# A change to a kernel

A Trainium2 kernel in raw Bass. Each change is traced through the code before it is run; then its result is given, and at the end why.

## The inputs

From the reference program:

~~~python
kernel_name = 'mk_hybrid_d2_jaxref_r8_eb51c3'
~~~

The reference program's inputs, by name, type and shape:

~~~text
L0_attn_a_x: float32 [4, 1024, 128]
L0_attn_a_Wq: float32 [128, 128]
L0_attn_a_Wk: float32 [128, 128]
L0_attn_a_Wv: float32 [128, 128]
L0_attn_b_Wq: float32 [128, 128]
L0_attn_b_Wk: float32 [128, 128]
L0_attn_b_Wv: float32 [128, 128]
L0_attn_b_Wff: float32 [128, 128]
L0_attn_b_bff: float32 [128]
L0_ffn_router_prob: float32 [4, 256, 4]
L0_ffn_norm_w: float32 [128]
L0_ffn_norm_b: float32 [128]
L0_ffn_q_w: float32 [128, 128]
L0_ffn_q_b: float32 [128]
L0_ffn_k_w: float32 [128, 128]
L0_ffn_k_b: float32 [128]
L0_ffn_v_w: float32 [128, 128]
L0_ffn_v_b: float32 [128]
L0_ffn_o_w: float32 [128, 128]
L0_ffn_o_b: float32 [128]
L1_attn_a_Wq: float32 [128, 1024]
L1_attn_a_bq: float32 [1024]
L1_attn_a_Wk: float32 [128, 1024]
L1_attn_a_bk: float32 [1024]
L1_attn_a_Wv: float32 [128, 1024]
L1_attn_a_bv: float32 [1024]
L1_attn_a_Wproj: float32 [1024, 128]
L1_attn_a_bproj: float32 [128]
L1_attn_a_wq_feat: float32 [64, 32]
L1_attn_a_wk_feat: float32 [64, 32]
L1_attn_b_Wq: float32 [128, 128]
L1_attn_b_Wk: float32 [128, 128]
L1_attn_b_Wv: float32 [128, 128]
L1_attn_b_Wg1: float32 [128, 16]
L1_attn_b_Wg2: float32 [16, 128]
L1_attn_b_bg2: float32 [128]
L1_attn_b_Wg: float32 [128, 128]
L1_attn_b_g_norm_w: float32 [8]
L1_attn_b_Wo: float32 [128, 128]
L1_ffn_router_ln_scale: float32 [128]
L1_ffn_router_ln_bias: float32 [128]
L1_ffn_router_w: float32 [8, 128]
L1_ffn_router_b: float32 [8]
L1_ffn_expert_ln_scale: float32 [8, 128]
L1_ffn_expert_ln_bias: float32 [8, 128]
L1_ffn_w1: float32 [8, 512, 128]
L1_ffn_b1: float32 [8, 512]
L1_ffn_w2: float32 [8, 128, 512]
L1_ffn_b2: float32 [8, 128]
~~~

## The kernel

This version passes the check below. Parts that the changes do not touch are left out, as marked.

~~~python
from contextlib import ExitStack
import concourse.bass as bass
from concourse import mybir
F32 = mybir.dt.float32
F32R = mybir.dt.float32r
BF16 = mybir.dt.bfloat16
ALU = mybir.AluOpType
ACT = mybir.ActivationFunctionType
AX = mybir.AxisListType.X
P = 128
D = 128
B = 4
T = 1024
TILES = T // P
NT = B * TILES
BANK = 512
# ... lines 17 to 25 left out
        self.bank = ctx.enter_context(nc.psum_tensor("banks", [P, 8, BANK], F32))
# ... lines 27 to 32 left out
def wait_past(engine, semaphore, value):
    if not (isinstance(value, int) and value <= 0):
        engine.wait_ge(semaphore, value)
# ... lines 36 to 40 left out
def load_stage(core, x_dram):
    nc = core.nc
    core.stage = "load"
    x_in, filled, shaped = core.sem("x_in"), core.sem("filled"), core.sem("shaped")
    with nc.Block() as block:
        @block.sync
        def _(sp):
            for b in range(B):
                sp.dma_start(core.x[:, b * TILES:(b + 1) * TILES, :],
                             x_dram[b].rearrange("(i p) d -> p i d", p=P)).then_inc(x_in, 16)
            sp.wait_ge(x_in, 16 * B)
# ... lines 52 to 62 left out
def store_stage(core, out_dram):
    nc = core.nc
    core.stage = "store"
    stored = core.sem("stored")
    with nc.Block() as block:
        @block.sync
        def _(sp):
            for b in range(B):
                sp.dma_start(out_dram[b].rearrange("(i p) d -> p i d", p=P),
                             core.x[:, b * TILES:(b + 1) * TILES, :]).then_inc(stored, 16)
            sp.wait_ge(stored, 16 * B)
class LayerNorm:
    STEPS = 2 * TILES
    def __init__(self, core, ctx, name="ln"):
        self.core = core
# ... lines 78 to 85 left out
        before = it * self.STEPS
# ... lines 87 to 96 left out
def causal_stage(core, wq_t, wk_t, wv_t):
    nc, x, bank = core.nc, core.x, core.bank
    core.stage = "causal"
# ... lines 100 to 104 left out
    scored, masked, maxed, shifted, probs = s_("scored"), s_("masked"), s_("maxed"), s_("shifted"), s_("probs")
    p_turned, pt_copied, mixed, inverted, added = (
        s_("p_turned"), s_("pt_copied"), s_("mixed"), s_("inverted"), s_("added"))
# ... lines 108 to 110 left out
    with ExitStack() as ctx:
        sb = lambda name, shape, dtype=F32: core.sbuf(ctx, name, shape, dtype)
# ... lines 113 to 121 left out
        with nc.Block() as block:
# ... lines 123 to 128 left out
            def _(pool):
# ... lines 130 to 133 left out
                with pool.Fori(0, B) as it:
                    ln.rstd_of(pool, it)
            @block.vector
            def _(dve):
# ... lines 138 to 146 left out
                def turn(it, first, last_turn):
# ... lines 148 to 152 left out
                    def row_max(qt):
# ... lines 154 to 159 left out
                        dve.tensor_reduce(top[:, qt:qt + 1], row, AX, ALU.max).then_inc(maxed, 1)
                        dve.wait_ge(maxed, it * TILES + (qt + 1))
# ... lines 162 to 170 left out
                    def finish(qt):
                        dve.wait_ge(probs, it * TILES + (qt + 1))
                        dve.reciprocal(inverse[:, qt:qt + 1], total[:, qt:qt + 1]).then_inc(inverted, 1)
                        dve.wait_ge(inverted, it * TILES + (qt + 1))
                        dve.wait_ge(mixed, it * TILES + (qt + 1))
# ... lines 176 to 191 left out
                turns(dve, B, turn)
            @block.scalar
            def _(act):
                with act.Fori(0, B) as it:
# ... lines 196 to 205 left out
                    for qt in range(TILES):
# ... lines 207 to 212 left out
                        act.activation(p[:, qt % 2, 0:(qt + 1) * P], row, ACT.Exp, bias=shift[:, qt:qt + 1],
                                       scale=scale, accum_out=total[:, qt:qt + 1]).then_inc(probs, 1)
            @block.tensor
            def _(pe):
                pe.wait_ge(w_in, 48)
                with pe.Fori(0, B) as it:
# ... lines 219 to 236 left out
                    def scores(qt):
                        s = 2 * (qt % 2)
                        if qt >= 2:
                            pe.wait_ge(probs, it * TILES + (qt - 1))
                        for lo in range(0, (qt + 1) * P, BANK):
                            n = min(BANK, (qt + 1) * P - lo)
                            last = pe.matmul(bank[:, s + lo // BANK, 0:n], q_t[:, qt * P:(qt + 1) * P],
                                             k_t[:, lo:lo + n], start=True, stop=True)
                        last.then_inc(scored, 1)
                    def turn_probs(qt):
                        pe.wait_ge(probs, it * TILES + (qt + 1))
                        for n, (q, g) in enumerate(groups):
                            if q != qt:
                                continue
                            if n >= 2:
                                pe.wait_ge(pt_copied, it * NG + (n - 1))
                            for kt in range(4 * g, min(4 * g + 4, qt + 1)):
                                last = pe.transpose(bank[:, 4 + n % 2, (kt - 4 * g) * P:(kt - 4 * g + 1) * P],
                                                    p[:, qt % 2, kt * P:(kt + 1) * P], core.ident[:])
                            last.then_inc(p_turned, 1)
                    def mix_values(qt):
                        if qt >= 2:
                            pe.wait_ge(added, it * TILES + (qt - 1))
                        for kt in range(qt + 1):
                            if kt % 4 == 0:
                                n = groups.index((qt, kt // 4))
                                pe.wait_ge(pt_copied, it * NG + (n + 1))
                            last = pe.matmul(bank[:, 6 + qt % 2, 0:D], p_t[:, qt % 2, kt * P:(kt + 1) * P],
                                             v[:, kt, :], start=(kt == 0), stop=(kt == qt))
                        last.then_inc(mixed, 1)
                    scores(0)
                    for qt in range(TILES):
                        if qt + 1 < TILES:
                            scores(qt + 1)
                        if qt:
                            mix_values(qt - 1)
                        turn_probs(qt)
                    mix_values(TILES - 1)
class Heads:
    GROUP = 4
    def __init__(self, core, ctx, name, heads, kind):
        nc = core.nc
        self.core, self.name, self.heads, self.kind = core, name, heads, kind
        self.width = D // heads
        self.groups = heads // self.GROUP
        self.total = B * self.groups
        self.pairs = [2, 1] if kind == F32R else [3, 2, 1]
        self.parts = len(self.pairs)
# ... lines 285 to 289 left out
        shape = [self.total, self.slabs, self.per_tile, self.parts, self.width, T]
# ... lines 291 to 293 left out
        core.stage = name
        self.values = core.sbuf(ctx, "values", [P, self.total, TILES, self.GROUP * 32])
        self.mixed = core.sbuf(ctx, "mixed", [P, self.total, TILES, self.gw])
# ... lines 297 to 301 left out
        self.parts_out = core.sem("parts_out")
        self.v_in = [core.sem("v_in0"), core.sem("v_in1")]
        self.LOADS = self.per_tile * (self.parts + sum(self.pairs))
    def plain(self, ap):
        return ap.bitcast(F32) if self.kind == F32R else ap
    def rows_of(self, j, extra=0):
        base = j % self.per_tile * self.span
        return slice(base, base + self.rows + extra), j // self.per_tile
    def load(self, sp, n, k):
        for h in range(self.per_tile):
            at = h * self.span
            for a, count in enumerate(self.pairs):
                end = at + count * self.width
                src = self.k_parts[bass.ds(n, 1), :, h, 0:count].rearrange("o s c e t -> (c e) (o s) t")
                sp.dma_start(self.plain(self.k_stack[at:end, k]), src).then_inc(self.qk_in[k], 16)
                src = self.q_parts[bass.ds(n, 1), :, h, a].rearrange("o s e t -> e (o s) t")
                for c in range(count):
                    rows = slice(at + c * self.width, at + (c + 1) * self.width)
                    sp.dma_start(self.plain(self.q_stack[rows, k]), src).then_inc(self.qk_in[k], 16)
                at = end
        sp.dma_start(self.v[:, k], self.values[:, bass.ds(n, 1)].rearrange("p o i c -> p (o i) c")).then_inc(
            self.v_in[k], 16)
# ... lines 324 to 327 left out
def project_stage(core, hd, w, masked):
    nc, x, bank = core.nc, core.x, core.bank
    core.stage = hd.name + "_p"
# ... lines 331 to 335 left out
    cut, ones_set, parts_out = s_("cut"), s_("ones_set"), hd.parts_out
    chunks = T // BANK
    NW = len(w) - 1
    with ExitStack() as ctx:
        sb = lambda name, shape, dtype=F32: core.sbuf(ctx, name, shape, dtype)
# ... lines 341 to 343 left out
        if masked:
# ... lines 345 to 348 left out
            first = sb("first", [P, TILES, D])
# ... lines 350 to 352 left out
        rest = sb("rest", [P, 2, T]) if hd.parts == 3 else None
        parts = [sb("q_cut", [P, hd.parts, T], hd.kind), sb("k_cut", [P, hd.parts, T], hd.kind)]
        CUTS = 2 * hd.parts - 2
        with nc.Block() as block:
            @block.sync
            def _(sp):
# ... lines 359 to 367 left out
                def store(it):
                    for n, dram in enumerate((hd.q_parts, hd.k_parts)):
                        sp.wait_ge(cut, (it * 2 + (n + 1)) * CUTS)
                        for part in range(hd.parts):
                            dst = dram[bass.ds(it * hd.groups, hd.groups), :, :, part].rearrange(
                                "g s h e t -> (g s h) e t")
                            sp.dma_start(dst, hd.plain(parts[n][:, part, :])).then_inc(parts_out, 16)
                store(0)
                sp.wait_ge(ones_set, 1)
                sp.wait_ge(parts_out, 32 * hd.parts)
# ... lines 378 to 380 left out
                with sp.Fori(1, B) as it:
                    store(it)
            @block.gpsimd
            def _(pool):
# ... lines 385 to 398 left out
                def residuals(it):
                    pool.wait_ge(normed, (it + 1) * TILES * (2 if masked else 1))
                    for i in range(TILES):
                        row = tile_at(x, it * TILES + i)
                        if masked:
                            pool.tensor_tensor(row, row, first[:, i, :], ALU.add).then_inc(residual, 1)
# ... lines 405 to 424 left out
                with pool.Fori(1, B - 1) as it:
                    residuals(it)
                    factors(it + 1)
                residuals(B - 1)
                pool.wait_ge(residual, B * TILES * (2 if masked else 1))
            @block.vector
            def _(dve):
                def normalise(it):
# ... lines 433 to 442 left out
                    if masked:
                        for i in range(TILES):
                            dve.tensor_scalar(first[:, i, :], tile_at(x, it * TILES + i), ln.moments[:, i, 0:1],
                                              ln.rstd[:, i:i + 1], ALU.subtract, ALU.mult).then_inc(normed, 1)
                def cut_parts(it, n, whole):
                    done = (it * 2 + n) * CUTS
                    dve.wait_ge(qk_copied, it * 4 + 2 * (n + 1))
                    wait_past(dve, parts_out, it * 32 * hd.parts)
                    dve.tensor_copy(parts[n][:, 0, :], whole[:]).then_inc(cut, 1)
                    dve.wait_ge(cut, done + 1)
                    if hd.parts == 2:
                        dve.tensor_tensor(parts[n][:, 1, :], whole[:], hd.plain(parts[n][:, 0, :]),
                                          ALU.subtract).then_inc(cut, 1)
                        return
                    dve.tensor_tensor(rest[:, n, :], whole[:], parts[n][:, 0, :], ALU.subtract).then_inc(cut, 1)
                    dve.wait_ge(cut, done + 2)
                    dve.tensor_copy(parts[n][:, 1, :], rest[:, n, :]).then_inc(cut, 1)
                    dve.wait_ge(cut, done + 3)
                    dve.tensor_tensor(parts[n][:, 2, :], rest[:, n, :], parts[n][:, 1, :],
# ... lines 462 to 482 left out
                        ln.moments_of(dve, it + 1)
                    cut_parts(it, 0, q_t)
                    if not last_turn:
                        normalise(it + 1)
                    cut_parts(it, 1, k_t)
                    if first_turn:
                        dve.wait_ge(w_in, 16 * NW)
                        dve.wait_ge(v_set, 2)
                    store_values(it)
                turns(dve, B, turn)
            @block.scalar
            def _(act):
                act.wait_ge(w_in, 16 * NW)
                with act.Fori(0, B) as it:
                    act.wait_ge(projected, it * 6)
                    for c in range(chunks):
                        act.wait_ge(turned, it * chunks + (c + 1))
                        dst = h_t[:, c * BANK:(c + 1) * BANK]
                        if masked:
                            act.activation(dst, bank[:, c, :], ACT.Identity, bias=norm_b[:],
                                           scale=norm_w[:]).then_inc(ht_copied, 1)
                        else:
                            act.activation(dst, bank[:, c, :], ACT.Copy).then_inc(ht_copied, 1)
                    act.wait_ge(cut, it * 2 * CUTS)
                    for n, whole in enumerate((q_t, k_t)):
                        for c in range(chunks):
                            act.wait_ge(projected, it * 6 + (2 * n + c + 1))
                            dst = whole[:, c * BANK:(c + 1) * BANK]
                            if masked:
                                act.activation(dst, bank[:, 2 + 2 * n + c, :], ACT.Identity,
                                               bias=(q_bias, k_bias)[n][:]).then_inc(qk_copied, 1)
                            else:
                                act.activation(dst, bank[:, 2 + 2 * n + c, :], ACT.Copy).then_inc(qk_copied, 1)
            @block.tensor
            def _(pe):
                pe.wait_ge(w_in, 16 * NW)
                with pe.Fori(0, B) as it:
                    for c in range(chunks):
                        if masked:
                            pe.wait_ge(normed, it * 2 * TILES + 4 * (c + 1))
                        else:
                            pe.wait_ge(normed, it * TILES + 4 * (c + 1))
                        for i in range(4):
                            last = pe.transpose(bank[:, c, i * P:(i + 1) * P], h[:, 4 * c + i, :], core.ident[:])
                        last.then_inc(turned, 1)
                    pe.wait_ge(ht_copied, it * chunks + chunks)
                    pe.wait_ge(qk_copied, it * 4)
                    for n, weight in enumerate((wq, wk)):
                        for c in range(chunks):
                            for lo, hi, m in experts(masked, 4 * c, 4 * c + 4):
                                last = pe.matmul(bank[:, 2 + 2 * n + c, (lo - 4 * c) * P:(hi - 4 * c) * P],
                                                 weight[0:m, :], h_t[0:m, lo * P:hi * P], start=True, stop=True)
                            last.then_inc(projected, 1)
                    pe.wait_ge(v_copied, it * 2 * hd.groups)
                    for c in range(2):
                        for lo, hi, m in experts(masked, 4 * c, 4 * c + 4):
                            for t in range(lo, hi):
                                last = pe.matmul(bank[:, 6 + c, (t - 4 * c) * P:(t - 4 * c + 1) * P],
                                                 h_t[0:m, t * P:(t + 1) * P], wv[0:m, :], start=True, stop=True)
                        last.then_inc(projected, 1)
def attend_stage(core, hd):
    nc, bank = core.nc, core.bank
    core.stage = hd.name + "_a"
    s_ = core.sem
    G, W, T2 = hd.GROUP, hd.width, T // 2
    scale = float(D) ** -0.5
    LOADS, qk_in, v_in = hd.LOADS, hd.qk_in, hd.v_in
    q_stack, k_stack, v = hd.q_stack, hd.k_stack, hd.v
    scored, maxed, top_made, high_made, shifts_made = (
        s_("scored"), s_("maxed"), s_("top_made"), s_("high_made"), s_("shifts_made"))
    shift_turned, shift_copied, shift_in = s_("shift_turned"), s_("shift_copied"), s_("shift_in")
    shifted, probs, mixed, mix_copied, mix_turned, inverted, written = (
        s_("shifted"), s_("probs"), s_("mixed"), s_("mix_copied"), s_("mix_turned"), s_("inverted"), s_("written"))
    RING, ITEMS, PAIRS = 3, 32, 16
    ST, MIX = 4, 7
    UNITS = 2 * hd.total
    SHIFT_LOADS = 2 * hd.per_tile * 16
    def place(u, m):
        return (17 * u + (8 if m < 2 else 9) + m) % 2 * 2
    def special_place(u):
# ... lines 563 to 575 stand in the diff
                def shift_load(u, ui):
                    k, qc = ui % 4 // 2, ui % 2
                    sp.wait_ge(shift_copied, u + 1)
                    for part in range(2):
                        for h in range(hd.per_tile):
                            row = h * hd.span + hd.rows + part
                            heads = slice(part * G + h, part * G + G, hd.per_tile)
                            sp.dma_start(hd.plain(q_stack[row:row + 1, k, :, qc * T2:(qc + 1) * T2]),
                                         hd.plain(shift_rows[heads, qc, :])).then_inc(shift_in, 16)
                shift_load(0, 0)
                sp.wait_ge(hd.parts_out, 32 * hd.parts * B)
                def turn(it, first, last):
                    for ui in range(4):
                        u, k = it * 4 + ui, ui // 2
                        if ui % 2 == 0 and not (first and k == 0) and not (last and k == 1):
                            sp.wait_ge(mixed, u * TILES)
                            hd.load(sp, it * 2 + k + 1, (k + 1) % 2)
                        if not (last and ui == 3):
                            shift_load(u + 1, ui + 1)
                turns(sp, hd.total // 2, turn)
            @block.vector
            def _(dve):
                def maximum(u, ui, m):
                    a, i, half, at = m // 8, m // 2 % 4, m % 2, place(ui, m)
                    dve.wait_ge(scored, u * PAIRS + (m + 1))
                    dve.tensor_reduce(halves[:, half, i, 2 * a:2 * a + 2], bank[:, at:at + 2, :], AX, ALU.max).then_inc(maxed, 1)
                def shifts(u):
                    dve.wait_ge(maxed, (u + 1) * PAIRS)
                    dve.wait_ge(shift_turned, u)
                    dve.tensor_tensor(top[:], halves[:, 0], halves[:, 1], ALU.max).then_inc(top_made, 1)
                    dve.wait_ge(top_made, u + 1)
                    dve.tensor_scalar(shift[:, :, 0, :], top[:], -1.0, None, ALU.mult).then_inc(high_made, 1)
                    dve.wait_ge(high_made, u + 1)
                    dve.scalar_tensor_tensor(shift[:, :, 1, :], top[:], -1.0, shift[:, :, 0, :], ALU.mult,
                                             ALU.subtract).then_inc(shifts_made, 1)
                def write_mixed(u, ui, it, at):
                    rows = bank[:, at, :].rearrange("p (i j r) -> p i j r", i=4, j=G)
                    dve.wait_ge(mix_turned, u + 1)
                    wait_past(dve, written, u)
                    dve.reciprocal(inverse[:], rows[:, :, :, W]).then_inc(inverted, 1)
                    dve.wait_ge(inverted, u + 1)
                    dst = hd.mixed[:, bass.ds(it * 2 + ui // 2, 1), ui % 2 * 4:ui % 2 * 4 + 4, :].rearrange(
                        "p o i (j e) -> p (o i) j e", e=W)
                    dve.tensor_tensor(dst, rows[:, :, :, 0:W], inverse[:].unsqueeze(3).broadcast_to([P, 4, G, W]),
                                      ALU.mult).then_inc(written, 1)
                for m in range(PAIRS):
                    maximum(0, 0, m)
                shifts(0)
                for m in range(PAIRS // 2):
                    maximum(1, 1, m)
                def turn(it, first, last):
                    for ui in range(4):
                        u = it * 4 + ui
                        for kt in range(TILES):
                            for m in range(2 * kt, 2 * kt + 2):
                                if kt < 4 and not (last and ui == 3):
                                    maximum(u + 1, ui + 1, m + PAIRS // 2)
                                if kt >= 4 and not (last and ui >= 2):
                                    maximum(u + 2, ui + 2, m - PAIRS // 2)
                            if kt == 3 and not (last and ui == 3):
                                shifts(u + 1)
                            if kt == 4 and not (first and ui == 0):
                                write_mixed(u - 1, (ui - 1) % 4, it if ui else it - 1, special_place(ui))
                turns(dve, hd.total // 2, turn)
                write_mixed(UNITS - 1, 3, hd.total // 2 - 1, special_place(4))
            @block.scalar
            def _(act):
                def exponential(u, kt, j):
# ... lines 644 to 651 stand in the diff
                    if not (isinstance(u, int) and u < 2):
                        act.wait_ge(shift_in, (u - 1) * SHIFT_LOADS)
                    act.activation(shift_rows[:, ui % 2, :], bank[0:8, at + 1, :], ACT.Copy).then_inc(shift_copied, 1)
                def copy_mix(u):
                    act.wait_ge(mixed, (u + 1) * TILES)
                    if not (isinstance(u, int) and u < 1):
# ... lines 658 to 663 stand in the diff
                        for kt in range(TILES):
                            for j in range(G):
                                exponential(u, kt, j)
                                if kt == 0 and j == 3 and not (first and ui == 0):
                                    copy_mix(u - 1)
                                if kt == 5 and j == 1 and not (last and ui == 3):
                                    copy_shifts(u + 1, ui + 1, special_place(ui))
                turns(act, hd.total // 2, turn)
                copy_mix(UNITS - 1)
            @block.tensor
            def _(pe):
                def scores(u, ui, m, k, qc):
                    a, i, half = m // 8, m // 2 % 4, m % 2
                    at, q_at = place(ui, m), qc * T2 + i * P
                    if m == 3:
                        if not (isinstance(u, int) and u < 1):
                            pe.wait_ge(shift_copied, u)
                        if not (isinstance(u, int) and u < 3):
                            pe.wait_ge(written, u - 2)
                        if isinstance(u, int) and u < 1:
                            pe.wait_ge(maxed, 2)
                    else:
                        wait_past(pe, maxed, u * PAIRS + (m if m == 2 else m - 1))
                    for h in range(2):
                        rows, slab = hd.rows_of(2 * a + h)
                        last = pe.matmul(bank[:, at + h, :], q_stack[rows, k, slab, q_at:q_at + P],
                                         k_stack[rows, k, slab, half * BANK:(half + 1) * BANK], start=True, stop=True)
                    last.then_inc(scored, 1)
                def turn_shifts(u, at):
                    pe.wait_ge(shifts_made, u + 1)
                    for i in range(4):
                        last = pe.matmul(bank[0:8, at + 1, i * P:(i + 1) * P],
                                         shift[:, i].rearrange("p c j -> p (c j)"),
                                         core.ident_bf[:], start=True, stop=True)
                    last.then_inc(shift_turned, 1)
                def turn_mix(u, at):
                    pe.wait_ge(mix_copied, u + 1)
                    for i in range(4):
                        last = pe.transpose(bank[:, at, i * P:(i + 1) * P], mix[:, i * P:(i + 1) * P], core.ident[:])
                    last.then_inc(mix_turned, 1)
                def shifted_scores(u, kt, k, qc, j):
                    n = 4 * kt + j
                    wait_for_bank(u, n)
                    rows, slab = hd.rows_of(j, 2)
                    pe.matmul(bank[:, ST + n % RING, :], k_stack[rows, k, slab, kt * P:(kt + 1) * P],
                              q_stack[rows, k, slab, qc * T2:(qc + 1) * T2], start=True, stop=True).then_inc(shifted, 1)
# ... lines 710 to 721 stand in the diff
                for m in range(2):
                    scores(1, 1, m, 0, 1)
                pe.wait_ge(maxed, PAIRS + 1)
                turn_shifts(0, special_place(-1))
                for m in range(2, PAIRS // 2):
                    scores(1, 1, m, 0, 1)
                pe.wait_ge(shift_in, SHIFT_LOADS)
                for j in range(RING):
                    shifted_scores(0, 0, 0, 0, j)
                def turn(it, first, last):
                    for ui in range(4):
                        u, k, qc = it * 4 + ui, ui // 2, ui % 2
                        for kt in range(TILES):
                            s = u * TILES + kt
                            end = last and ui == 3
                            if kt == 4 and qc == 0 and not (last and k == 1):
# ... lines 738 to 747 stand in the diff
                                        shifted_scores(u, n // 4, k, qc, n % 4)
                                    elif not end:
# ... lines 750 to 771 stand in the diff
def turns(engine, count, turn):
    turn(0, True, False)
    with engine.Fori(1, count - 1) as it:
        turn(it, False, False)
    turn(count - 1, False, True)
def output_stage(core, hd, masked):
    nc, x, bank = core.nc, core.x, core.bank
    core.stage = hd.name + "_o"
    s_ = core.sem
    wo = hd.wo
    staged, turned, copied, projected, added = (
        s_("staged"), s_("turned"), s_("copied"), s_("projected"), s_("added"))
    with ExitStack() as ctx:
        sb = lambda name, shape, dtype=F32: core.sbuf(ctx, name, shape, dtype)
        m_, m_t = sb("m", [P, TILES, D]), sb("m_t", [P, T])
        with nc.Block() as block:
            @block.vector
            def _(dve):
                with dve.Fori(0, B) as it:
                    dve.wait_ge(turned, it * 2)
                    for g in range(hd.groups):
                        src = hd.mixed[:, bass.ds(it * hd.groups + g, 1)].rearrange("p o i c -> p (o i) c")
                        dve.tensor_copy(m_[:, :, g * hd.gw:(g + 1) * hd.gw], src).then_inc(staged, 1)
                    for c in range(2):
                        dve.wait_ge(projected, it * 2 + (c + 1))
                        for lo, hi, m in experts(masked, 4 * c, 4 * c + 4):
                            row = x[:, bass.ds(it * TILES + lo, hi - lo), 0:m]
                            src = bank[:, 4 + c, (lo - 4 * c) * P:(hi - 4 * c) * P].rearrange(
                                "p (i d) -> p i d", d=D)[:, :, 0:m]
                            dve.tensor_tensor(row, row, src, ALU.add).then_inc(added, 1)
            @block.scalar
            def _(act):
                with act.Fori(0, B) as it:
                    for c in range(2):
                        act.wait_ge(turned, it * 2 + (c + 1))
                        act.wait_ge(projected, it * 2)
                        act.activation(m_t[:, c * BANK:(c + 1) * BANK], bank[:, c, :], ACT.Copy).then_inc(copied, 1)
            @block.tensor
            def _(pe):
                pe.wait_ge(hd.wo_in, 16)
                with pe.Fori(0, B) as it:
                    pe.wait_ge(staged, (it + 1) * hd.groups)
                    for c in range(2):
                        for i in range(4):
                            last = pe.transpose(bank[:, c, i * P:(i + 1) * P], m_[:, 4 * c + i, :], core.ident[:])
                        last.then_inc(turned, 1)
                    pe.wait_ge(added, it * len(experts(masked, 0, TILES)) * (1 if masked else 2))
                    for c in range(2):
                        pe.wait_ge(copied, it * 2 + (c + 1))
                        for lo, hi, m in experts(masked, 4 * c, 4 * c + 4):
                            for t in range(lo, hi):
                                last = pe.matmul(bank[:, 4 + c, (t - 4 * c) * P:(t - 4 * c) * P + m],
                                                 m_t[0:m, t * P:(t + 1) * P], wo[0:m, 0:m], start=True, stop=True)
                        last.then_inc(projected, 1)
def heads_layer(core, name, heads, w, masked, kind):
    with ExitStack() as ctx:
        hd = Heads(core, ctx, name, heads, kind)
        project_stage(core, hd, w, masked)
        attend_stage(core, hd)
        output_stage(core, hd, masked)
class Front:
    def __init__(self, core, ctx, second_eps=None, spare=0):
        self.core, self.second_eps = core, second_eps
        self.ln = LayerNorm(core, ctx)
        self.h = core.sbuf(ctx, "h", [P, TILES, D + spare])
        self.h_t = core.sbuf(ctx, "h_t", [P, T])
        self.normed, self.turned, self.copied = core.sem("normed"), core.sem("turned"), core.sem("ht_copied")
        if second_eps is not None:
            self.second, self.both = core.sbuf(ctx, "second", [P, TILES]), core.sbuf(ctx, "both", [P, TILES])
            self.small = core.sem("small")
    def on_vector(self, dve, it):
        self.ln.moments_of(dve, it)
        self.normalise(dve, it)
    def normalise(self, dve, it):
        ln = self.ln
        if self.second_eps is None:
            dve.wait_ge(ln.scaled, it + 1)
            rstd = ln.rstd
        else:
            dve.wait_ge(self.small, (it + 1) * 5)
# ... lines 852 to 886 left out
def kernel_attention_stage(core, w):
    nc, x, bank = core.nc, core.x, core.bank
    core.stage = "lin"
    s_ = core.sem
    H, DH, F, HT = 16, 64, 32, 4
# ... lines 892 to 899 left out
    with ExitStack() as ctx:
        sb = lambda name, shape, dtype=F32: core.sbuf(ctx, name, shape, dtype)
# ... lines 902 to 918 left out
        with nc.Block() as block:
# ... lines 920 to 927 left out
            def _(pool):
# ... lines 929 to 939 left out
                def turn(it, first, last):
# ... lines 941 to 946 left out
                turns(pool, B, turn)
            @block.vector
            def _(dve):
# ... lines 950 to 972 left out
                def turn(it, first, last):
# ... lines 974 to 1014 left out
                turns(dve, B, turn)
            @block.scalar
            def _(act):
                act.wait_ge(prep_copied, 6)
                front.on_scalar(act, 0)
                def turn(it, first, last):
                    wait_past(act, projected, it * 2)
                    for n in range(8):
                        t, c = n // 2, n % 2
                        act.wait_ge(featured, it * 16 + (n + 1))
                        act.activation(q_f[:, t, c * BANK:(c + 1) * BANK], bank[:, 2 + n % 2, :], ACT.Exp,
                                       bias=bias_q[:, t:t + 1]).then_inc(q_ready, 1)
                    for i in range(TILES):
                        act.wait_ge(biased, it * TILES + (i + 1))
                        act.activation(k_f[:, i, :], k_raw[:, i % 2, :], ACT.Exp).then_inc(k_ready, 1)
                    if not last:
                        front.on_scalar(act, it + 1)
                turns(act, B, turn)
            @block.tensor
            def _(pe):
# ... lines 1035 to 1061 left out
                def turn(it, first, last):
# ... lines 1063 to 1122 left out
                turns(pe, B, turn)
EXPERTS, HIDDEN, HC = 8, 512, 4
ROUTER_EPS = 1e-6
BIAS_BANK = 4
class Mixture:
    def __init__(self, core, ctx, name):
        nc = core.nc
        self.core, self.name = core, name
        core.stage = name
        sb = lambda n, shape, dtype=F32: core.sbuf(ctx, n, shape, dtype)
# ... lines 1133 to 1136 left out
        self.x_parts = [sb(f"x_{part}", [P, B * T], F32R) for part in ("high", "low")]
        self.gates_t = nc.dram_tensor(f"{name}_gates_t", [EXPERTS, B * T], F32, kind="Internal").ap()
class RawWeights:
    def __init__(self, core, ctx, mx):
        core.stage = mx.name + "_w"
        sb = lambda name, shape: core.sbuf(ctx, name, shape)
# ... lines 1143 to 1145 left out
        self.core, self.loaded, self.folded = core, core.sem("loaded"), core.sem("folded")
# ... lines 1147 to 1159 left out
    nc, bank = core.nc, core.bank
    core.stage = mx.name + "_w"
# ... lines 1162 to 1179 left out
def route_stage(core, mx, w, raw):
    nc, bank = core.nc, core.bank
    core.stage = mx.name + "_r"
# ... lines 1183 to 1188 left out
    with ExitStack() as ctx:
        sb = lambda name, shape, dtype=F32: core.sbuf(ctx, name, shape, dtype)
# ... lines 1191 to 1200 left out
        with nc.Block() as block:
            @block.sync
            def _(sp):
# ... lines 1204 to 1207 left out
                with sp.Fori(0, B) as it:
# ... lines 1209 to 1211 left out
                sp.wait_ge(gates_out, 16 * B)
            @block.gpsimd
            def _(pool):
# ... lines 1215 to 1219 left out
                with pool.Fori(1, B) as it:
# ... lines 1221 to 1224 left out
            def _(dve):
# ... lines 1226 to 1233 left out
                def turn(it, first, last):
# ... lines 1235 to 1269 left out
                turns(dve, B, turn)
            @block.scalar
            def _(act):
                front.on_scalar(act, 0)
                def turn(it, first, last):
                    act.wait_ge(steps, it * 11 + 3)
                    act.activation(e_[:], logit[:], ACT.Exp).then_inc(exped, 1)
# ... lines 1277 to 1282 left out
                    if first:
                        act.wait_ge(raw.loaded, 96)
                        act.activation(mx.w2[0][:], raw.w2[:], ACT.Copy).then_inc(w2_cut, 1)
                turns(act, B, turn)
            @block.tensor
            def _(pe):
# ... lines 1289 to 1301 left out
                def turn(it, first, last):
# ... lines 1303 to 1306 left out
                    if not first:
# ... lines 1308 to 1311 left out
                    if first:
                        pe.wait_ge(raw.loaded, 96)
                        raw.fold_shift(pe, range(EXPERTS // 2))
                turns(pe, B, turn)
def experts_stage(core, mx):
    nc, x, bank = core.nc, core.x, core.bank
    core.stage = mx.name + "_e"
    s_ = core.sem
    CHUNKS, STEPS, LAG, RING, GATES = B * T // BANK, EXPERTS * HC, 3, 8, 4
# ... lines 1321 to 1326 left out
    with ExitStack() as ctx:
        sb = lambda name, shape, dtype=F32: core.sbuf(ctx, name, shape, dtype)
        gate = sb("gate", [P, GATES, BANK])
        h = sb("h", [P, RING, BANK])
        h_parts = [sb("h_high", [P, RING, BANK], F32R), sb("h_low", [P, RING, BANK], F32R)]
        part = sb("part", [P, 2, BANK])
        total = sb("total", [P, BANK])
        with nc.Block() as block:
# ... lines 1335 to 1345 left out
            def _(dve):
# ... lines 1347 to 1357 left out
                def chunk(it, first):
                    for s in range(STEPS):
                        n, slot = it * STEPS + s, s % RING
                        dve.wait_ge(active, n + 1)
                        wait_past(dve, met, it * STEPS + (s - RING + 1))
# ... lines 1363 to 1366 left out
                        if s % HC == HC - 1 and not (first and s < HC):
                            gated_part(it, (s - LAG - HC) // HC)
                        if s == TURN_AT + 2 and not first:
# ... lines 1370 to 1391 left out
            def _(act):
                def chunk(it):
                    for s in range(STEPS):
                        act.wait_ge(hidden, it * STEPS + (s + 1))
                        wait_past(act, cut, it * STEPS + (s - RING + 1))
                        act.activation(h[:, s % RING, :], bank[:, HID + s % 4, :], ACT.Gelu,
# ... lines 1398 to 1402 left out
            def _(pe):
# ... lines 1404 to 1410 left out
                def to_output(it, s):
# ... lines 1412 to 1415 left out
                    for n, (a, b) in enumerate(PRODUCTS):
                        last = pe.matmul(bank[:, OUT + e % 2, :], mx.w2[a][:, s % STEPS, :], h_parts[b][:, s % RING, :],
# ... lines 1418 to 1425 left out
                def chunk(it, first):
                    for s in range(STEPS):
                        to_hidden(it, s)
                        if not (first and s < LAG):
                            to_output(it, s - LAG)
                        if s == TURN_AT and not first:
# ... lines 1432 to 1446 left out
def recurrent_stage(core, w):
    nc, x, bank = core.nc, core.x, core.bank
    core.stage = "rec"
    s_ = core.sem
    H, DH, RANK, PAIRS, UNITS = 16, 8, 16, 8, 16
# ... lines 1452 to 1465 left out
    with ExitStack() as ctx:
        sb = lambda name, shape, dtype=F32: core.sbuf(ctx, name, shape, dtype)
# ... lines 1468 to 1471 left out
        pick_d, pick_v = sb("pick_d", [P, PAIRS * P], F32R), sb("pick_v", [P, PAIRS * P], F32R)
        same = sb("same", [P, 2 * DH])
        gather = sb("gather", [P, PAIRS, P])
# ... lines 1475 to 1480 left out
        state = sb("state", [P, 2, PAIRS, BANK])
# ... lines 1482 to 1484 left out
        with nc.Block() as block:
# ... lines 1486 to 1492 left out
            def _(pool):
                pool.memset(gather[:], 0.0).then_inc(filled, 1)
                with pool.Fori(0, B) as it:
                    front.on_gpsimd(pool, it)
            @block.vector
            def _(dve):
# ... lines 1499 to 1511 left out
                for s in range(PAIRS):
# ... lines 1513 to 1546 left out
                def outer_product(it, c, s):
                    u, slot = it * UNITS + (8 * c + s), s % 2
# ... lines 1549 to 1551 left out
                def turn(it, first, last):
                    if not first:
# ... lines 1554 to 1557 left out
                    for n in range(3):
# ... lines 1559 to 1566 left out
                        if n == 0 and not first:
# ... lines 1568 to 1572 left out
                    if not first:
                        tail(it - 1, 1, 2)
                    outer_product(it, 0, 0)
                    for c in range(2):
                        for s in range(PAIRS):
                            u, slot = it * UNITS + (8 * c + s), s % 2
# ... lines 1579 to 1583 left out
                            if 8 * c + s < UNITS - 1:
# ... lines 1585 to 1595 left out
                turns(dve, B, turn)
            @block.scalar
            def _(act):
                act.wait_ge(w_in, 144)
                def tail(it, c, part):
                    n = it * 2 + c
                    if part == 0:
                        act.wait_ge(gathered, it * UNITS + 8 * (c + 1))
# ... lines 1604 to 1613 left out
                def turn(it, first, last):
                    if not first:
# ... lines 1616 to 1618 left out
                    if not first:
                        tail(it - 1, 1, 2)
                    act.wait_ge(rest_cut, it * 4)
                    for at, n in enumerate(ORDER):
# ... lines 1623 to 1629 left out
                        if at == 0:
# ... lines 1631 to 1633 left out
                            act.activation(size[:], size[:], ACT.Exp, scale=-1.0).then_inc(gate_steps, 1)
                            act.wait_ge(gate_steps, it * 3 + 2)
                            act.activation(size[:], size[:], ACT.Ln, bias=1.0).then_inc(gate_steps, 1)
                        if at == 2 and not first:
                            tail(it - 1, 1, 3)
                    act.wait_ge(gate_min, it * 2 + 2)
                    act.activation(decay[:], floor[:], ACT.Exp, scale=GATE_SCALE).then_inc(gates_out, 1)
# ... lines 1641 to 1644 left out
                    for c in range(2):
                        for s in range(PAIRS):
                            u, slot = it * UNITS + (8 * c + s), s % 2
# ... lines 1648 to 1658 left out
                turns(act, B, turn)
            @block.tensor
            def _(pe):
# ... lines 1662 to 1665 left out
                def spread_pair(it, c, s):
                    u, slot = it * UNITS + (8 * c + s), s % 2
                    cols, pick = slice(c * BANK, (c + 1) * BANK), slice(s * P, (s + 1) * P)
                    for n, picks, dst, ready, free, back in (
# ... lines 1670 to 1672 left out
                        pe.matmul(bank[:, dst, :], picks[:, pick], high[n][:, cols], start=True, stop=False)
                        pe.matmul(bank[:, dst, :], picks[:, pick], low[n][:, cols], start=False, stop=True).then_inc(ready, 1)
                def gather_pair(it, c, s):
                    u, slot = it * UNITS + (8 * c + s), s % 2
# ... lines 1677 to 1679 left out
                    pe.matmul(bank[:, GATHERED, :], gather[:, s, :], q_state[:, slot, :], start=(s == 0),
                              stop=(s == PAIRS - 1)).then_inc(gathered, 1)
# ... lines 1682 to 1699 left out
                def turn(it, first, last):
                    if not first:
# ... lines 1702 to 1710 left out
                    if not first:
# ... lines 1712 to 1723 left out
                    for c in range(2):
                        for s in range(PAIRS):
                            if 8 * c + s < UNITS - 1:
# ... lines 1727 to 1733 left out
                    gather_pair(it, 1, PAIRS - 1)
# ... lines 1735 to 1737 left out
                turns(pe, B, turn)
def program(nc, a, out):
    with ExitStack() as ctx:
        core = Core(nc, ctx)
# ... lines 1742 to 1831 left out
def kernel(**inputs):
# ... lines 1833 to 1838 left out
    out = nc.dram_tensor("out", (B, T, D), F32, kind="ExternalOutput").ap()
    program(nc, a, out)
    return run_bass_kernel_spmd(nc, [arrays], core_ids=[0]).results[0]["out"]
~~~

## The check

Each version is built for the chip and then run in the instruction-level simulator with its race detector on. The run must end, and the outputs must be finite and agree with the reference within bounds. A version can fail by a data race, a semaphore race, a deadlock, NaN or inf, wrong values, a read of memory that it has not written, or a refusal by the build. The simulator fills memory that was never written with NaN and refuses most reads of bytes that still belong to an earlier tile.

## Change 1, to the kernel above

~~~diff
--- before.py
+++ after.py
@@ -563,13 +563,13 @@
         return (17 * u + 10) % 2 * 2
     with ExitStack() as ctx:
         sb = lambda name, shape, dtype=F32: core.sbuf(ctx, name, shape, dtype)
-        p = sb("p", [P, 2, G, T2])
         halves = sb("halves", [P, 2, 4, G])
         top = sb("top", [P, 4, G])
         shift = sb("shift", [P, 4, 2, G], BF16)
         shift_rows = sb("shift_rows", [8, 2, T2], hd.kind)
         mix = sb("mix", [P, T2])
         inverse = sb("inverse", [P, 4, G])
+        p = sb("p", [P, 4, G, T2])
         with nc.Block() as block:
             @block.sync
             def _(sp):
@@ -644,8 +644,8 @@
                     n = 4 * kt + j
                     act.wait_ge(shifted, u * ITEMS + (n + 1))
                     if j == 0:
-                        wait_past(act, mixed, u * TILES + (kt - 1))
-                    act.activation(p[:, kt % 2, j, :], bank[:, ST + n % RING, :], ACT.Exp,
+                        wait_past(act, mixed, u * TILES + (kt - 3))
+                    act.activation(p[:, kt % 4, j, :], bank[:, ST + n % RING, :], ACT.Exp,
                                    scale=scale).then_inc(probs, 1)
                 def copy_shifts(u, ui, at):
                     act.wait_ge(shift_turned, u + 1)
@@ -658,6 +658,7 @@
                         act.wait_ge(mix_turned, u)
                     act.activation(mix[:], bank[:, MIX, :], ACT.Copy).then_inc(mix_copied, 1)
                 copy_shifts(0, 0, special_place(-1))
+                act.wait_ge(hd.parts_out, 32 * hd.parts * B)
                 def turn(it, first, last):
                     for ui in range(4):
                         u = it * 4 + ui
@@ -710,12 +711,16 @@
                 def wait_for_bank(u, n):
                     last = n - RING if n >= RING else max(range(n, ITEMS, RING)) - ITEMS
                     wait_past(pe, probs, u * ITEMS + (last + 1))
-                def mix_values(s, kt, k):
-                    pe.wait_ge(probs, s * G + G)
+                def mix_values(s, kt, k, c):
+                    if c == 0:
+                        pe.wait_ge(probs, s * G + G)
+                    cols = slice(c * P * 2, (c + 1) * P * 2)
                     for j in range(G):
-                        last = pe.matmul(bank[32 * j:32 * j + 32, MIX, :], v[:, k, kt, 32 * j:32 * j + 32],
-                                         p[:, kt % 2, j, :], start=(kt == 0), stop=(kt == TILES - 1))
-                    last.then_inc(mixed, 1)
+                        last = pe.matmul(bank[32 * j:32 * j + 32, MIX, cols], v[:, k, kt, 32 * j:32 * j + 32],
+                                         p[:, kt % 4, j, cols], start=(kt == 0 and c == 0),
+                                         stop=(kt == TILES - 1 and c == 1))
+                    if c == 1:
+                        last.then_inc(mixed, 1)
                 pe.wait_ge(qk_in[0], 16 * LOADS)
                 for m in range(PAIRS):
                     scores(0, 0, m, 0, 0)
@@ -738,10 +743,6 @@
                                 pe.wait_ge(qk_in[(k + 1) % 2], (it + (1 + k)) * 16 * LOADS)
                             for h in range(2):
                                 m = 2 * kt + h
-                                if kt < 4 and not end:
-                                    scores(u + 1, ui + 1, m + PAIRS // 2, (ui + 1) % 4 // 2, (ui + 1) % 2)
-                                if kt >= 4 and not (last and ui >= 2):
-                                    scores(u + 2, ui + 2, m - PAIRS // 2, (ui + 2) % 4 // 2, (ui + 2) % 2)
                                 for j in range(2 * h, 2 * h + 2):
                                     n = 4 * kt + j + RING
                                     if n < ITEMS:
@@ -750,22 +751,32 @@
                                         if n == ITEMS:
                                             pe.wait_ge(shift_in, (u + 2) * SHIFT_LOADS)
                                         shifted_scores(u + 1, 0, (ui + 1) % 4 // 2, (ui + 1) % 2, n - ITEMS)
-                            if kt == 0:
-                                if qc == 0:
-                                    pe.wait_ge(v_in[k], (it + 1) * 16)
-                                if not (first and ui == 0):
-                                    pe.wait_ge(mix_copied, u)
-                            if kt == 4:
-                                if last and ui >= 2:
-                                    pe.wait_ge(maxed, UNITS * PAIRS)
-                                else:
-                                    pe.wait_ge(maxed, (u + 2) * PAIRS + 1)
-                                if not (first and ui == 0):
-                                    turn_mix(u - 1, special_place(ui))
-                                if not end:
-                                    turn_shifts(u + 1, special_place(ui))
-                            mix_values(s, kt, k)
+                                if kt < 4 and not end:
+                                    scores(u + 1, ui + 1, m + PAIRS // 2, (ui + 1) % 4 // 2, (ui + 1) % 2)
+                                if kt >= 4 and not (last and ui >= 2):
+                                    scores(u + 2, ui + 2, m - PAIRS // 2, (ui + 2) % 4 // 2, (ui + 2) % 2)
+                                if kt == 4 and h == 1:
+                                    if last and ui >= 2:
+                                        pe.wait_ge(maxed, UNITS * PAIRS)
+                                    else:
+                                        pe.wait_ge(maxed, (u + 2) * PAIRS + 1)
+                                    if not (first and ui == 0):
+                                        turn_mix(u - 1, special_place(ui))
+                                    if not end:
+                                        turn_shifts(u + 1, special_place(ui))
+                                if kt == 0:
+                                    if not (first and ui == 0):
+                                        mix_values(s - 1, TILES - 1, (ui - 1) % 4 // 2, h)
+                                    continue
+                                if kt == 1 and h == 0:
+                                    if qc == 0:
+                                        pe.wait_ge(v_in[k], (it + 1) * 16)
+                                    if not (first and ui == 0):
+                                        pe.wait_ge(mix_copied, u)
+                                mix_values(s - 1, kt - 1, k, h)
                 turns(pe, hd.total // 2, turn)
+                for h in range(2):
+                    mix_values(UNITS * TILES - 1, TILES - 1, 1, h)
                 pe.wait_ge(mix_copied, UNITS)
                 pe.wait_ge(written, UNITS - 2)
                 turn_mix(UNITS - 1, special_place(4))
~~~

### Trace

1. The diff, hunk by hunk.
- Attend allocations: `p` goes from `[P, 2, G, T2]` to `[P, 4, G, T2]` (16 KiB to 32 KiB per partition) and is allocated last. `halves`, `top`, `shift`, `shift_rows`, `mix`, `inverse` move to the front.
- `exponential`: the slot is `kt % 4`, the wait `mixed >= 8u + kt - 3`.
- Scalar prologue: new wait on `hd.parts_out`, after `copy_shifts(0, ...)`.
- `mix_values`: gains `c` and 256-column halves of bank 7. `start` only at kt 0, c 0; `stop` and the `mixed` increment only with c 1.
- `turn` on the tensor queue: `shifted_scores` moves before `scores`. The mix runs one kt late, one half per `h`, and waits for `v_in` and `mix_copied` move to kt 1. The special turns move inside kt 4, h 1.
- After the turns: two trailing `mix_values` calls.

2. Does the moved storage meet a store still in flight? The projection stage's printed code never waits for the last batch of `parts_out`, so `q_cut` and `k_cut` may still be read by DMA. The small buffers total 128+64+64+4096+2048+64 = 6464 bytes at the front. In the projection stage `parts` is allocated after `h_t`, `q_t`, `k_t`. Their `sb` lines are left out, but each holds T fp32 columns, 4 KiB, which puts `parts` beyond 6464 bytes if they are local there. The 32 KiB `p` can reach `parts`; its first writer is `exponential(0, 0, 0)`, behind `act.wait_ge(hd.parts_out, 32 * hd.parts * B)`. Each batch issues 2*parts DMAs of 16, so the constant is the full total, the same one `sp` uses. The Trainium skill's DMA page says only the full increment means completion, and this is the full one.

3. Could that wait hang? The stores were issued before this block began and depend on nothing in it. `copy_shifts(0)` comes before the wait, so `shift_load(0, 0)` on `sp` is not held by it.

4. Space. The growth is 16 KiB. With eight heads in F32R, the visible holders are x 16, values 32, mixed 16, v 8 and q/k stacks about 32, then 38.3 for this stage: roughly 142 KiB of 208. Sixteen heads give a similar sum. The full total cannot be formed; nothing points at the limit.

5. Ring of four `p` slots. For item s = 8u+kt, the earlier holder is s-4, whose mix brings `mixed` to s-3 = 8u+kt-3, exactly the wait. First unit: kt 0..3 give values at or below 0, skipped; kt 4 waits for 1. Middle, u=5, kt=0: waits 37, i.e. item 36 mixed, while slot 0 held item 36. `mixed` fires on c 1's last matmul, and matmuls complete in program order, so c 0's reads are also finished.

6. Data readiness in the mix. `mix_values(s - 1, kt - 1, k, h)` with h=0 waits `probs >= 4(s-1)+4`; h=1 follows on the same queue. At kt 0 the call uses tile 7 and `(ui - 1) % 4 // 2`: ui 0 gives 1, ui 1 gives 0, ui 2 gives 0, ui 3 gives 1, all the previous unit's slot. `first and ui == 0` skips it. Last item: `UNITS*TILES - 1`, tile 7, slot 1. Every item gets both halves once.

7. Does one `start` cover both column halves? At kt 0, c 0, each j starts its own quadrant at partition 32j. The Trainium skill's PSUM page says `first_mm` clears the bits of the whole 2 KiB bank over the written quadrants. So c 1 with `start=False` finds columns 256..511 clear and overwrites; later kts add to both. No other matmul writes bank 7: the ring uses 4..6 and places use 0..3. `stop` has no effect on the stored data there.

8. Bank 7 against the scalar copy. `copy_mix(u-1)` waits `mixed >= 8u`, reached at kt 0, h 1 of unit u. The next writer is tile 0 at kt 1, h 0, after `pe.wait_ge(mix_copied, u)`. Nothing writes bank 7 in between.

9. Can the later `mixed` cause a deadlock? Kt 0: h 0 issues shifted n=3,4 (waits probs 32u+1, +2), and h 1 issues n=5,6 (waits +3, +4). Scalar performs exponentials 0..3, the last needing only n=3, then waits in `copy_mix(u-1)` for 8u. The tensor queue needs only those four to reach mix c 1, so it gets through. Kt 1 then issues n=7,8, needing exponentials 4 and 5, after the copy. Exponential kt 5 needs `mixed` 8u+2, issued by kt 2. No cycle.

10. Special turns. At kt 4, h 1 both scores m=0,1 of u+2 have been issued, so `maxed >= 16(u+2)+1` is reachable: Vector takes both maxima before `write_mixed`. `special_place(ui)` is the pair of m=0 (parity u), now drained; m=1 and m=2 use the other pair. M=3 returns to it at kt 5, h 1, waiting `shift_copied >= u+2` and `written >= u`. Is `copy_shifts(u+1)` reached? It follows exponential n=21, whose shifted score is issued at kt 4, and shifted n=25,26 now precede this score and need exponentials 22,23. Scalar does the shift copy between 21 and 22, needing `shift_turned` from kt 4 (its `shift_in` wait is already met), then proceeds. It closes.

11. Unit boundary. At kt 7, n=32 waits `shift_in` and probs 32(u+1)-1, exponential 30, already fed by n=30 at kt 6; n=33 needs exponential 31, fed at h 0, j 0. Its `mixed` wait 8u+4 was met by kt 4.

12. Loads. `hd.load` waits `mixed >= 8u` at even ui, which is after every tensor read of that slot by u-2 and u-1, including the delayed v read. Its `qk_in` wait sits at kt 4, after kt 0 raised `mixed`. `v_in[k]` is waited on at kt 1 before the slot's first mix, and its next load needs a much later `mixed`. At the last unit, `last and ui >= 2` waits UNITS*16, all produced at ui 2.

13. Tail. The two halves raise `mixed` to UNITS*8, then `copy_mix(UNITS - 1)` releases `mix_copied`. The written wait of UNITS-2 is met at last ui 3.

14. Weighing. No printed line yields a race, a cycle or a stale read. The riskiest new access is the larger `p` over stores still in flight, closed by the new `parts_out` wait; the second is the unstarted column half, closed by the bank-wide clear. The remaining doubt is the hidden layout. The forecast is that the version passes.

Verdict before the run: it passes the check (chance of passing: 87 in 100).

### Result

The version passed the check. It also gave the right result on a Trainium2 chip.

## Why change 1 passed

A near version failed with a data race:

~~~text
RaceCondition: Single-core race (core 0)
WRITE(nested1_a_halves) without proper synchronization with prior op READ(nested1_p_k_cut) that updates nested1_parts_out to 240, but this WRITE only waited on nested1_parts_out >= 192 since its last clear or decrement (8 increments before that are not counted). The prior op is SDMA packets on HWDGE queue of SP (qSPDynamicHW) engines 0,1,2,3,4,5,6,7 (#53 on engine 0).
[cut]
~~~

From that version to this one:

~~~diff
--- before.py
+++ after.py
@@ -564,5 +564,4 @@
     with ExitStack() as ctx:
         sb = lambda name, shape, dtype=F32: core.sbuf(ctx, name, shape, dtype)
-        p = sb("p", [P, 4, G, T2])
         halves = sb("halves", [P, 2, 4, G])
         top = sb("top", [P, 4, G])
@@ -571,4 +570,5 @@
         mix = sb("mix", [P, T2])
         inverse = sb("inverse", [P, 4, G])
+        p = sb("p", [P, 4, G, T2])
         with nc.Block() as block:
             @block.sync
@@ -659,4 +659,5 @@
                     act.activation(mix[:], bank[:, MIX, :], ACT.Copy).then_inc(mix_copied, 1)
                 copy_shifts(0, 0, special_place(-1))
+                act.wait_ge(hd.parts_out, 32 * hd.parts * B)
                 def turn(it, first, last):
                     for ui in range(4):
@@ -717,5 +718,6 @@
                     for j in range(G):
                         last = pe.matmul(bank[32 * j:32 * j + 32, MIX, cols], v[:, k, kt, 32 * j:32 * j + 32],
-                                         p[:, kt % 4, j, cols], start=(kt == 0), stop=(kt == TILES - 1))
+                                         p[:, kt % 4, j, cols], start=(kt == 0 and c == 0),
+                                         stop=(kt == TILES - 1 and c == 1))
                     if c == 1:
                         last.then_inc(mixed, 1)
~~~

The riskiest point is SBUF reuse. The last batch's stores may still be reading `q_cut` and `k_cut` when the attend stage first writes there.

In the near version the 32 KiB `p` came first, so `halves` started 32768 bytes in. The message puts it on `k_cut`. Vector's last visible wait was `wait_past(dve, parts_out, it * 32 * hd.parts)` at `it` = 3; the message's 192 gives `hd.parts` = 2. The full count is 256. The store reaching 240 is likely `k_cut` part 0 of the last batch.

Here `halves` and the other small buffers occupy the first 6464 bytes. `p` spans 6464 to 39232 and still covers that address. Its first writer stands behind `act.wait_ge(hd.parts_out, 32 * hd.parts * B)`. The message supplies the rule that the write must wait for the store's count. The DMA skill page says only the full count proves completion.

The near version also had `start=(kt == 0)` on both column halves. By the PSUM skill page, `first_mm` clears the whole bank's bits in the written quadrants, so c 1 would clear c 0's bits and kt 1 would overwrite kt 0's sum. Its run stopped at the race, so that effect is not run. `start=(kt == 0 and c == 0)` removes it.

The trace in hindsight. The forecast was right. Step 2 decided it with the `parts_out` wait, and step 7 closed the bank-wide clear.

Step 13 is false: "The written wait of UNITS-2 is met at last ui 3". `write_mixed(u - 1)` brings `written` to u, so UNITS-2 is reached at ui 2 of the last turn; ui 3 gives UNITS-1. The wait is still met. Step 12's "all produced at ui 2" is loose too: the last unit's first eight maxima come at ui 1 of the last turn and the other eight at ui 2, so the total is complete in time.

The layout in step 2 rested on left-out `sb` lines, and the space sum in step 4 on an estimate for the stacks. The pass settles both for the build and the race detector. The near message confirms that the region 32768 bytes in overlaps `k_cut`.

To carry over. When a change enlarges or reorders a stage's SBUF buffers, find which ones land on a buffer that an earlier stage's DMA stores may still be reading, and check that each first writer is ordered after those stores complete, as by a wait for the full store count. When an accumulated matmul output is split by columns inside one PSUM bank and the pieces accumulate in turns on the same quadrants, check that only the first piece carries `start`.
